# A change to a kernel

A Trainium2 kernel in Tile. Each change is traced through the code before it is run; then its result is given, and at the end why.

## The inputs

From the reference program:

~~~python
kernel_name = 'mk_flamingo_gated_d2_seqx_r2_d0c4ad'
~~~

The reference program's inputs, by name, type and shape:

~~~text
x: float32 [4, 1024, 1024]
ctx_2048: float32 [4, 1024, 1024]
g_xattn: float32 [2]
g_ffn: float32 [2]
L0_ffn_weight: float32 [1024, 1024]
L0_ffn_norm_weight: float32 [1024]
L1_ffn_router_w: float32 [1024, 8]
L1_ffn_Wa: float32 [8, 1024, 128]
L1_ffn_Wb: float32 [8, 128, 1024]
~~~

## The kernel

This version passes the check below. Parts that the changes do not touch are left out, as marked.

~~~python
import math
from contextlib import ExitStack
import concourse.bass as bass
import concourse.tile as tile
from concourse import bass_isa, mybir
from concourse.ap import dram_disjoint_views
from concourse.masks import make_identity, make_upper_triangular
from concourse._compat import with_exitstack
F32 = mybir.dt.float32
BF16 = mybir.dt.bfloat16
I32 = mybir.dt.int32
U32 = mybir.dt.uint32
AF = mybir.ActivationFunctionType
ALU = mybir.AluOpType
AX = mybir.AxisListType
RED = bass_isa.ReduceOp
PSUM = bass.MemoryType.PSUM
DRAM = bass.MemoryType.DRAM
P = 128
D = 1024
NB = D // P
HALF = 512
NE = 8
TOP_K = 2
NC = 2 * NE
# ... lines 26 to 28 left out
W_COL, K_COL, B_COL, XW = D, D + 2, D + 3, D + 4
# ... lines 30 to 32 left out
W_EPS = 1e-6
# ... lines 34 to 56 left out
):
    nc = tc.nc
    B, S, _ = x.shape
    NT = B * S // P
    TPB = S // P
    xr = x.rearrange("b (t p) d -> (b t) p d", p=P)
    mr = media.rearrange("b (t p) d -> (b t) p d", p=P)
    vr = values.rearrange("(t p) d -> t p d", p=P)
    const = ctx.enter_context(tc.tile_pool(name="const", bufs=1))
    small = ctx.enter_context(tc.tile_pool(name="small", bufs=3))
    dram = ctx.enter_context(tc.tile_pool(name="dram", bufs=1, space=DRAM))
    ident = const.tile([P, P], F32, name="ident")
    make_identity(nc, ident)
# ... lines 70 to 73 left out
    half_c = const.tile([P, 1], F32, name="half_c")
    nc.gpsimd.memset(half_c, 0.5)
    halves_c = const.tile([P, NB], F32, name="halves_c")
# ... lines 77 to 85 left out
    wb_sb = const.tile([P, NE, D], F32, name="wb_sb")
    gamma_sb = wb_sb[:, NE // 2, :]
    nc.sync.dma_start(gamma_sb, gamma.partition_broadcast(P))
    mean_all = const.tile([P, NT], F32, name="mean_all")
    a_all = const.tile([P, NT], F32, name="a_all")
    amax_all = const.tile([P, NT], F32, name="amax_all")
    flat16 = wb_sb.rearrange("p e d -> p (e d)").bitcast(BF16)
    w0T = flat16[:, 0 : NB * D].rearrange("p (k d) -> p k d", k=NB)
    q16, qT16 = (flat16[:, i * D : (i + 1) * D] for i in (12, 13))
    w_scale = const.tile([P, 1], F32, name="w_scale")
    NTOK = NT * P
# ... lines 97 to 101 left out
    EARLY = 12
    assert EARLY <= ((NT - LATE) * P - (NE - 1) * (P - 1)) // P
# ... lines 104 to 107 left out
    x1_dram = [dram.tile([P, D], F32, name=f"x1_{t}", tag=f"x1_{t}") for t in range(NT)]
    def power(dst, src, exponent):
        nc.gpsimd.tensor_tensor(dst, src, exponent, ALU.pow)
# ... lines 111 to 123 left out
    def normalize(dst, src, mv, rstd, name, scale=1.0):
        if scale != 1.0:
            k = small.tile([P, 1], F32, tag="lnk", name=f"lnk_{name}")
            nc.vector.tensor_scalar(k, rstd, scale, None, ALU.mult)
        else:
            k = rstd
        nb = small.tile([P, 1], F32, tag="lnb", name=f"lnb_{name}")
        nc.vector.tensor_scalar(nb, mv[:, 0:1], k, -1.0, ALU.mult, ALU.mult)
        nc.scalar.activation(dst, src, AF.Identity, bias=nb, scale=k)
    def cols(k):
        return slice(k * P, (k + 1) * P)
    with ExitStack() as s1:
        w1 = s1.enter_context(tc.tile_pool(name="w1", bufs=2))
        wqp = s1.enter_context(tc.tile_pool(name="wqp", bufs=4))
        ps_t = s1.enter_context(tc.tile_pool(name="ps_t", bufs=2, space=PSUM))
# ... lines 139 to 146 stand in the diff
            return wb_sb[:, 7, :]
        class Fp8:
            def tiny(self, name):
                return small.tile(
                    [P, NB], F32, tag=f"{name}{self.name[0]}", name=f"{name}_{self.name}"
                )
            def add(self, sizes, src, up=None):
                name = self.name
                k16 = w1.tile([P, D], BF16, tag="k16", name=f"k16_{name}")
                if up is None:
                    nc.vector.tensor_scalar(k16, sizes, FP8_LIFT, FP8_FLOOR, ALU.mult, ALU.max)
                    y = src
                    nc.vector.tensor_tensor(y, src, k16, ALU.add)
                else:
                    y = w1.tile([P, D], F32, tag="y", name=f"y8_{name}")
                    for k in range(NB):
                        nc.vector.tensor_scalar(
                            k16[:, cols(k)], sizes[:, cols(k)], self.lift[:, k : k + 1],
                            FP8_FLOOR, ALU.mult, ALU.max,
                        )
                    for k in range(NB):
                        nc.vector.scalar_tensor_tensor(
                            y[:, cols(k)], src[:, cols(k)], up[:, k : k + 1],
                            k16[:, cols(k)], ALU.mult, ALU.add,
                        )
                self.q = w1.tile([P, D], BF16, tag=f"q{name[0]}", name=f"q8_{name}")
                nc.vector.tensor_tensor(self.q, y, k16, ALU.subtract)
            def spread_out(self, src, scale, bias=None):
                name = self.name
                self.y = w1.tile([P, D], F32, tag="y", name=f"y8_{name}")
                for k in range(NB):
                    if bias is None:
                        nc.scalar.activation(
                            self.y[:, cols(k)], src[:, cols(k)], AF.Copy, scale=scale[:, k : k + 1]
                        )
                    else:
                        nc.scalar.activation(
                            self.y[:, cols(k)], src[:, cols(k)], AF.Identity,
                            bias=bias[:, k : k + 1], scale=scale[:, k : k + 1],
# ... lines 186 to 203 stand in the diff
                nc.vector.tensor_reduce(
# ... lines 205 to 215 stand in the diff
                if not self.scaled:
                    self.lift = self.tiny("lift")
                    nc.vector.tensor_scalar(self.lift, self.up, FP8_LIFT, None, ALU.mult)
                self.down = self.tiny("down")
                nc.gpsimd.tensor_scalar(self.down, safe, 1.0 / FP8_MAX, None, ALU.mult)
            def magnitude(self):
                self.size = w1.tile([P, D], BF16, tag="sizew", name=f"size_{self.name}")
                nc.scalar.activation(self.size, self.c, AF.Abs)
            def scale(self):
                self.spread_out(self.c, self.up)
            def round(self):
                if self.scaled:
                    self.add(self.size, self.y)
                else:
# ... lines 230 to 238 stand in the diff
            def load(self):
                self.x = w1.tile([P, D], F32, tag="x", name=f"x_{self.t}", bufs=6)
                nc.sync.dma_start(self.x, xr[self.t])
            def sum(self):
                self.tot = small.tile([P, 1], F32, tag="tota", name=f"tot_a{self.t}")
                nc.scalar.activation(junk(), self.x, AF.Copy, accum_out=self.tot)
            def mean(self):
                self.mu = small.tile([P, 1], F32, tag="mua", name=f"mu_a{self.t}")
# ... lines 247 to 253 stand in the diff
            def variance(self):
                ve = small.tile([P, 1], F32, tag="vea", name=f"ve_a{self.t}")
                nc.vector.tensor_scalar(ve, self.tot2, 1.0 / D, LN_EPS, ALU.mult, ALU.add)
                self.rstd = small.tile([P, 1], F32, tag="rstda", name=f"rstd_a{self.t}")
                power(self.rstd, ve, neg_half)
            def range(self):
                sqmax = self.tiny("sqmax")
                nc.vector.tensor_reduce(
                    sqmax, self.sq.rearrange("p (b k) -> p b k", k=P), AX.X, ALU.max
                )
                self.amax = self.tiny("amax")
                power(self.amax, sqmax, halves_c)
                nc.gpsimd.tensor_scalar(
                    self.amax, self.amax, self.rstd, ACT_EPS, ALU.mult, ALU.max
                )
            def scales(self):
                inv = self.tiny("inv")
                nc.vector.reciprocal(inv, self.amax)
                self.up, self.off, self.down = (self.tiny(n) for n in ("up", "off", "down"))
                nc.gpsimd.tensor_scalar(self.up, inv, FP8_MAX, self.rstd, ALU.mult, ALU.mult)
                nc.gpsimd.tensor_scalar(self.off, self.up, self.mu, -1.0, ALU.mult, ALU.mult)
                nc.gpsimd.tensor_scalar(self.down, self.amax, 1.0 / FP8_MAX, None, ALU.mult)
            def scale(self):
                self.spread_out(self.x, self.up, self.off)
            def round(self):
                self.add(self.size, self.y)
            def restore(self):
                self.hd = w1.tile([P, NB, P], F32, tag="hd", name=f"hd_{self.t}")
                self.dequantize(self.hd)
            def transpose(self):
                self.pt = []
                for g in range(2):
                    pt = ps_t.tile([P, 4, P], F32, tag="pt", name=f"ptx_{self.t}_{g}")
                    for j in range(4):
                        nc.tensor.transpose(pt[:, j, :], self.hd[:, 4 * g + j, :], ident)
                    self.pt.append(pt)
            def take(self):
                self.hT = w1.tile([P, NB, P], F32, tag="hT", name=f"hT_{self.t}")
                for g in range(2):
                    nc.scalar.copy(self.hT[:, 4 * g : 4 * g + 4, :], self.pt[g])
            def product(self, hf):
                if hf == 0:
                    self.pm = ps_m.tile([P, D], F32, tag="mm", name=f"mm_{self.t}")
                wq = wqs[self.t // TPB, hf]
                for k in range(NB):
                    nc.tensor.matmul(
                        self.pm[:, hf * HALF : (hf + 1) * HALF], self.hT[:, k, :], wq[:, k, :],
                        start=(k == 0), stop=(k == NB - 1),
                    )
            def residual(self):
                t = self.t
                self.x1 = w1.tile([P, D], F32, tag="x1", name=f"x1s_{t}")
                tot = small.tile([P, 1], F32, tag="totr", name=f"tot_r{t}")
                nc.vector.scalar_tensor_tensor(
                    self.x1, self.pm, tg_x0, self.x, ALU.mult, ALU.add, accum_out=tot
                )
# ... lines 310 to 318 stand in the diff
                )
            def factor(self):
                t = self.t
                va = small.tile([P, 1], F32, tag="va", name=f"va_{t}")
                nc.vector.tensor_scalar(
                    va, self.tot3, (1.0 + RMS_EPS) / D, RMS_EPS * LN_EPS, ALU.mult, ALU.add
                )
                power(a_all[:, t : t + 1], va, neg_half)
            def extreme(self):
                t, a = self.t, a_all[:, self.t : self.t + 1]
                um = small.tile([P, 1], F32, tag="um", name=f"um_{t}")
                nc.vector.tensor_tensor_reduce(
                    wb_sb[:, 5, :], self.sq1, gamma_2, 1.0, 0.0, ALU.mult, ALU.max, um
# ... lines 332 to 339 stand in the diff
        def load_linear(hf):
            w = wqp.tile([P, NH, D], F32, tag="wq", name=f"w0_{hf}")
            nc.sync.dma_start(
                w, w_t[hf * HALF : (hf + 1) * HALF, :].rearrange("(j p) o -> p j o", p=P)
            )
            raw.extend(w[:, j, :] for j in range(NH))
        def ternary_sum(j):
            nc.scalar.activation(junk(), raw[j], AF.Abs, accum_out=part[:, j : j + 1])
        def ternary_scale():
            tot = small.tile([P, 1], F32, tag="wtot", name="wtot", bufs=1)
            nc.vector.tensor_reduce(tot, part, AX.X, ALU.add)
            tot_all = small.tile([P, 1], F32, tag="wtota", name="wtota", bufs=1)
            nc.gpsimd.partition_all_reduce(tot_all, tot, P, RED.add)
            nc.vector.tensor_scalar(
                w_scale, tot_all, 1.0 / (D * D), SCALE_EPS, ALU.mult, ALU.max
            )
            nc.vector.reciprocal(w_inv, w_scale)
        def ternary_block(j):
            w = raw[j]
            nc.vector.tensor_scalar(w, w, w_inv, 1.0, ALU.mult, ALU.min)
            nc.vector.tensor_scalar(w, w, -1.0, MAGIC, ALU.max, ALU.add)
            nc.scalar.activation(w0T[:, j, :], w, AF.Identity, bias=neg_magic)
        rows = [Rows(t) for t in range(NT)]
# ... lines 363 to 481 stand in the diff
            rows[NT - 1].extreme()
    rowmax = small.tile([P, 1], F32, tag="rowmax", name="rowmax", bufs=1)
    nc.vector.tensor_reduce(rowmax, amax_all, AX.X, ALU.max)
    power(rowmax, rowmax, half_c)
    a_scale = const.tile([P, 1], F32, name="a_scale")
    nc.gpsimd.partition_all_reduce(a_scale, rowmax, P, RED.max)
    nc.vector.tensor_scalar(a_scale, a_scale, SCALE_EPS, None, ALU.max)
    to_q = const.tile([P, 1], F32, name="to_q")
    nc.vector.reciprocal(to_q, a_scale)
    nc.vector.tensor_scalar(to_q, to_q, QP, None, ALU.mult)
    aq_all = const.tile([P, NT], F32, name="aq_all")
    nc.vector.tensor_scalar(aq_all, a_all, to_q, None, ALU.mult)
    f0_scale = const.tile([P, 1], F32, name="f0_scale")
    nc.vector.tensor_scalar(f0_scale, a_scale, 1.0 / QP, w_scale, ALU.mult, ALU.mult)
    nc.vector.tensor_tensor(f0_scale, f0_scale, tg_f0, ALU.mult)
    before = const.tile([P, P], BF16, name="before")
    make_upper_triangular(nc, before, float(APART), diag=False)
# ... lines 499 to 505 left out
    token = const.tile([P, NT], I32, name="token")
    nc.gpsimd.iota(token, pattern=[[P, NT]], base=0, channel_multiplier=1)
    seen = const.tile([P, NC], BF16, name="seen")
    nc.gpsimd.memset(seen, 0.0)
    wts = ctx.enter_context(tc.tile_pool(name="wts", bufs=1))
    wa_sb = wts.tile([P, NE, NB, P], F32, name="wa_sb")
    wr_sb = wts.tile([P, NB, NE], F32, name="wr_sb")
    eT_x = wts.tile([P, 2 * 4, XW], F32, name="eT_x")
    eT_all = [
        eT_x[:, 4 * i : 4 * i + 4, :].rearrange("p i m -> p (i m)")[:, 0 : 4 * D].rearrange(
            "p (i k j) -> p i k j", i=4, k=NB
# ... lines 517 to 519 left out
    w2 = ctx.enter_context(tc.tile_pool(name="w2", bufs=2))
    ps_s = ctx.enter_context(tc.tile_pool(name="ps_s", bufs=2, space=PSUM))
    ps_t = ctx.enter_context(tc.tile_pool(name="ps_t2", bufs=1, space=PSUM))
    ps_v = ctx.enter_context(tc.tile_pool(name="ps_v", bufs=2, space=PSUM))
    ps_a = ctx.enter_context(tc.tile_pool(name="ps_a", bufs=1, space=PSUM))
# ... lines 525 to 529 left out
    zero = w2.tile([P, XW], F32, tag="x", name="zero", bufs=6)
# ... lines 531 to 535 left out
    def late(t):
        return int(t >= NT - LATE)
    xs, kvs, qs, vTs = {}, {}, {}, {}
    def load_rows(t):
        xs[t] = w2.tile([P, XW], F32, tag="x", name=f"y_{t}", bufs=6)
        nc.sync.dma_start(xs[t][:, 0:D], x1_dram[t])
    def load_keys(t):
        kvs[t] = w2.tile([P, D], F32, tag="kv", name=f"kv_{t}")
        nc.sync.dma_start(kvs[t], mr[t])
    def load_values(t):
        vTs[t] = w2.tile([P, NB, P], F32, tag="vT", name=f"vT_{t}")
# ... lines 547 to 551 left out
    def halves(hf):
        return slice(hf * HALF, (hf + 1) * HALF)
    class BitLinear:
        def __init__(self, t):
            self.t, self.x = t, xs[t][:, 0:D]
        def scale(self):
            t = self.t
            self.u = wb_sb[:, 5, :]
            nc.vector.scalar_tensor_tensor(
                self.u, self.x, mean_all[:, t : t + 1], gamma_sb, ALU.subtract, ALU.mult
            )
# ... lines 563 to 571 left out
        def transpose(self):
            self.pt = ps_t.tile([P, NB, P], BF16, tag="pt", name=f"ptq_{self.t}")
            for k in range(NB):
                nc.tensor.transpose(self.pt[:, k, :], self.q[:, k * P : (k + 1) * P], ident16)
            self.qT = qT16.rearrange("p (k j) -> p k j", k=NB)
            nc.scalar.copy(self.qT, self.pt)
        def product(self, hf):
            cols = halves(hf)
            po = ps_a.tile([P, HALF], F32, tag="acc", name=f"f0_{self.t}_{hf}")
            for k in range(NB):
                nc.tensor.matmul(
                    po, self.qT[:, k, :], w0T[:, k, cols],
                    start=(k == 0), stop=(k == NB - 1),
                )
            self.po = po
        def add(self, hf):
            cols = halves(hf)
            nc.vector.scalar_tensor_tensor(
                self.x[:, cols], self.po, f0_scale, self.x[:, cols], ALU.mult, ALU.add
# ... lines 591 to 600 left out
        def queries(self):
            t = self.t
            qs[t] = w2.tile([P, D], F32, tag="q", name=f"q_{t}")
            nc.scalar.activation(qs[t], self.x, AF.Identity, bias=self.nb, scale=self.k)
    class Softmax:
        def __init__(self, t, mb):
            self.t, self.mb, self.name = t, mb, f"{t}_{mb}"
        def scores(self):
# ... lines 609 to 616 left out
            nc.vector.tensor_reduce(nmax, sc, AX.X, ALU.max, negate=True)
            self.rden = small.tile([P, 1], F32, tag="rden", name=f"rden_{self.name}")
            self.e = w2.tile([P, D], F32, tag="e", name=f"e_{self.name}", bufs=3)
# ... lines 620 to 623 left out
        def weights(self):
            nc.scalar.activation(self.e, self.e, AF.Copy, scale=self.rden)
        def turn(self):
            t, hf, j = self.t, self.mb // 4, self.mb % 4
            if j == 0:
                sq = w2.tile([P, 4, XW], F32, tag="sq", name=f"sq_{t}_{hf}")
                sqs[t] = sq.rearrange("p i m -> p (i m)")[:, 0 : 4 * D].rearrange(
                    "p (q k j b) -> p q k j b", q=4, k=NB, j=4
                )
            sq = sqs[t]
            nc.vector.transpose(
                sq[:, :, :, j, :], self.e.rearrange("p (k q a) -> p q k a", k=NB, q=4)
            )
            if j == 3:
                eT = eT_all[hf]
                for i in range(4):
                    for q in range(4):
                        nc.sync.dma_start(
                            eT[32 * q : 32 * q + 32, i, :, :],
                            sq[32 * i : 32 * i + 32, q, :, :, :].rearrange(
# ... lines 644 to 646 left out
                eTs[t, hf] = eT
        def cross(self):
            t, j = self.t, self.mb % 4
            if j == 0:
                eT = w2.tile([P, 4, XW], F32, tag="sq", name=f"eT_{t}")
                eTs[t, 1] = eT.rearrange("p i m -> p (i m)")[:, 0 : 4 * D].rearrange(
                    "p (k m) -> p k m", k=NB
                )
            eT = eTs[t, 1].rearrange("p k (j m) -> p k j m", j=4)
            pts = [
                pool.tile([P, 4, P], F32, tag=tag, name=f"pt_e_{self.name}_{tag}")
                for pool, tag in ((ps_t, "pt"), (ps_a, "acc"))
            ]
            for g, pt in enumerate(pts):
                for i in range(4):
                    k = 4 * g + i
                    nc.tensor.transpose(pt[:, i, :], self.e[:, k * P : (k + 1) * P], ident)
            nc.scalar.copy(eT[:, 0:4, j, :], pts[0])
            nc.vector.tensor_copy(eT[:, 4:8, j, :], pts[1])
    def crossed(t, mb):
        return t == NT - 1 and mb >= 4
    sqs, eTs, avs = {}, {}, {}
    def attend(t, hf, piece):
        if piece == 0:
            avs[t] = ps_v.tile([P, HALF], F32, tag="av", name=f"av_{t}_{hf}")
        eT, po = eTs[t, hf], avs[t]
        for k in (2 * piece, 2 * piece + 1):
            if crossed(t, 4 * hf):
# ... lines 675 to 678 left out
            nc.tensor.matmul(
                out_ap, vTs[t][:, k, :], weights, start=(k == 0), stop=(k == NB - 1)
            )
    def attended(t, hf):
        cols, x = halves(hf), xs[t]
        nc.vector.scalar_tensor_tensor(
            x[:, cols], avs[t], tg_x1, x[:, cols], ALU.mult, ALU.add
        )
    class Route:
        def __init__(self, t):
            self.t, self.x = t, xs[t]
        def moments(self):
# ... lines 691 to 700 left out
            power(self.nrm, self.nrm, half_c)
# ... lines 702 to 704 left out
        def normalize(self):
# ... lines 706 to 708 left out
            self.h = w2.tile([P, D], F32, tag="h", name=f"hm_{t}", bufs=1)
            nc.scalar.activation(
                self.h, self.x[:, 0:D], AF.Identity, bias=nb, scale=self.rstd
            )
        def transpose(self, g):
            if g == 0:
                self.hT = w2.tile([P, NB, P], F32, tag="mT", name=f"hmT_{self.t}", bufs=1)
            self.pt = ps_t.tile([P, 4, P], F32, tag="pt", name=f"pt_hmT_{self.t}_{g}")
            for j in range(4):
                k = 4 * g + j
                nc.tensor.transpose(
                    self.pt[:, j, :], self.h[:, k * P : (k + 1) * P], ident
                )
        def take(self, g):
            nc.scalar.copy(self.hT[:, 4 * g : 4 * g + 4, :], self.pt)
        def logits(self):
            self.pr = ps_a.tile([P, NE], F32, tag="acc", name=f"pr_{self.t}")
            for k in range(NB):
                nc.tensor.matmul(
                    self.pr, self.hT[:, k, :], wr_sb[:, k, :],
                    start=(k == 0), stop=(k == NB - 1),
                )
        def softmax(self):
# ... lines 732 to 736 left out
            nc.vector.tensor_reduce(lmax, lg, AX.X, ALU.max, negate=True)
# ... lines 738 to 740 left out
        def choose(self):
# ... lines 742 to 744 left out
            top = small.tile([P, 8], F32, tag="top", name=f"top_{t}")
            nc.vector.max(top, pe)
            idx = small.tile([P, 8], U32, tag="idx", name=f"idx_{t}")
            nc.vector.max_index(idx, top, pe)
# ... lines 749 to 751 left out
            nc.vector.tensor_tensor(wsum, top[:, 0:1], top[:, 1:2], ALU.add)
            nc.vector.reciprocal(wsum, wsum)
            rw = small.tile([P, 3], F32, tag="rw", name=f"rw_{t}")
            nc.vector.tensor_scalar(rw[:, 0:2], top[:, 0:2], wsum, tg_f1, ALU.mult, ALU.mult)
            nc.vector.tensor_scalar(rw[:, 2:3], top[:, 0:1], wsum, tg_f1, ALU.mult, ALU.mult)
# ... lines 757 to 778 left out
        def count(self):
            self.pk = ps_t.tile([P, NC], F32, tag="pt", name=f"pk_{self.t}")
            nc.tensor.matmul(self.pk, steps16, seen, start=True, stop=False)
            nc.tensor.matmul(self.pk, before, self.oh, start=False, stop=True)
        def enlist(self):
            t = self.t
            ahead = small.tile([P, NC], F32, tag="ahead", name=f"ahead_{t}")
            nc.vector.tensor_tensor(ahead, self.pk, self.oh, ALU.mult)
            nc.vector.tensor_tensor(seen, seen, self.oh, ALU.add)
            rank = small.tile([P, TOP_K], F32, tag="rank", name=f"rank_{t}")
            nc.vector.tensor_reduce(
                rank, ahead.rearrange("p (i e) -> p i e", i=TOP_K), AX.X, ALU.add
            )
            self.slot = small.tile([P, TOP_K], I32, tag="slot", name=f"slot_{t}")
# ... lines 793 to 804 left out
    def step(t, mb, before):
        now = Softmax(t, mb) if 0 <= t < NT else None
        lin, lin2 = lins.get(t + 1), lins.get(t + 2)
        done = t - 1 if 0 < t <= NT else None
# ... lines 809 to 825 left out
        elif mb == 1:
            if lin:
                lin.product(1)
# ... lines 829 to 832 left out
            if lin2:
                lin2.scale()
        elif mb == 2:
# ... lines 836 to 841 left out
        elif mb == 3:
# ... lines 843 to 847 left out
        elif mb == 4:
# ... lines 849 to 852 left out
        elif mb == 5:
# ... lines 854 to 858 left out
        elif mb == 6:
            if route:
                route.choose()
        elif mb == 7:
# ... lines 863 to 872 left out
        elif mb == 5 and lin2:
            lin2.transpose()
        elif mb == 6 and lin2:
            lin2.product(0)
        if before and crossed(before.t, before.mb):
            before.cross()
        if mb == 0 and 0 <= t < NT:
            load_values(t)
        if mb == 2 and t + 3 < NT:
            load_rows(t + 3)
            lins[t + 3] = BitLinear(t + 3)
        if mb == 3 and 0 <= t + 1 < NT:
# ... lines 885 to 887 left out
        elif mb == 4 and 0 < t <= NE:
            load_expert(t - 1)
        return now
    plans = ctx.enter_context(tc.tile_pool(name="plans", bufs=1))
# ... lines 892 to 907 left out
    class Plan:
# ... lines 909 to 912 left out
        def tile(self, name, rows, cols=1, dtype=F32):
            tag = f"{name}_{self.name}" if name in ("idx", "experts", "taken") else name
            return plans.tile([rows, cols], dtype, tag=tag, name=f"{name}_{self.name}")
        def measure(self):
# ... lines 917 to 922 left out
            nc.vector.tensor_scalar(u, u, MAGIC, MAGIC, ALU.add, ALU.subtract)
            if e:
                nc.vector.tensor_tensor(u[0 : e.nc, :], u[0 : e.nc, :], e.taken, ALU.subtract)
# ... lines 926 to 928 left out
        def place(self):
# ... lines 930 to 936 left out
            nc.vector.tensor_tensor(starts, ends, self.units, ALU.subtract)
            self.vals = self.tile("vals", n, 2)
            nc.vector.memset(self.vals[:, 1:2], 1.0)
            nc.vector.tensor_scalar(
                self.vals[:, 0:1], row_f[0:n, :], float(LIST), starts, ALU.mult, ALU.subtract
# ... lines 942 to 946 left out
            self.of = self.tile("of", n, self.n)
# ... lines 948 to 951 left out
            if not e:
# ... lines 953 to 955 left out
                nc.vector.tensor_scalar(
                    self.taken, ends, float(self.n), first, ALU.min, ALU.subtract
                )
        def find(self):
# ... lines 960 to 966 left out
            nc.vector.tensor_scalar(rest, row_f[0:m, :], float(NROW), None, ALU.subtract)
# ... lines 968 to 970 left out
            rows = self.tile("rows", m, dtype=I32)
            nc.vector.tensor_scalar(rows, rows_f, float(NROW), None, ALU.add)
            self.lists = w2.tile([P, P * APART], I32, tag="h", name=f"lists_{self.name}", bufs=1)
            src = list_dram if self.earlier else lists[0]
            nc.gpsimd.indirect_dma_start(
                self.lists[0:m, :], None, src[:, :], bass.IndirectOffsetOnAxis(ap=rows[:, :1], axis=0)
            )
        def list(self):
            m = self.n
            lists_f = w2.tile([P, P], F32, tag="mT", name=f"lists_f_{self.name}", bufs=1)
# ... lines 981 to 984 left out
            pl = ps_t.tile([P, m], F32, tag="pt", name=f"pl_{self.name}")
            nc.tensor.transpose(pl, lists_f, ident[0:m, 0:m])
# ... lines 987 to 992 left out
    class Unit:
# ... lines 994 to 998 left out
        def gather(self):
# ... lines 1000 to 1002 left out
            elif j < 10:
# ... lines 1004 to 1006 left out
            if place is None:
                place = w2.tile([P, XW], F32, tag="x", name=f"xg_{s}", bufs=6)
            self.x, self.to = place, place[:, 0:D]
            src = x3_parts[0][0 : (NT - LATE) * P] if self.plan is early else x3_dram
# ... lines 1011 to 1024 left out
        def normalize(self):
            self.h = w2.tile([P, D], F32, tag="kv", name=f"hg_{self.s}")
            nc.scalar.activation(
                self.h, self.x[:, 0:D], AF.Identity,
                bias=self.x[:, B_COL : B_COL + 1], scale=self.x[:, K_COL : K_COL + 1],
            )
        def transpose(self):
            s = self.s
            self.hT = w2.tile([P, NB, P], F32, tag="q", name=f"hgT_{s}")
            if self.plan is early:
                pt = ps_s.tile([P, NB, P], F32, tag="sc", name=f"pt_hg_{s}")
                pts = [pt[:, 0:4, :], pt[:, 4:8, :]]
            else:
                pts = [
                    pool.tile([P, 4, P], F32, tag=tag, name=f"pt_hg_{s}_{tag}")
                    for pool, tag in ((ps_t, "pt"), (ps_a, "acc"))
                ]
            for k in range(NB):
                nc.tensor.transpose(
                    pts[k // 4][:, k % 4, :], self.h[:, k * P : (k + 1) * P], ident
                )
            for g, pt in enumerate(pts):
                nc.scalar.copy(self.hT[:, 4 * g : 4 * g + 4, :], pt)
        def choose(self):
# ... lines 1049 to 1052 left out
            self.wa = arena["w"][:, self.s % 2, 0:D].rearrange("p (k r) -> p k r", k=NB)
# ... lines 1054 to 1058 left out
        def fetch(self):
            nc.vector.tensor_copy(
                self.wb, wb_sb[:, bass.ds(self.e, 1), :].rearrange("p o d -> p (o d)")
            )
        def down(self):
            s = self.s
            po = ps_v.tile([P, P], F32, tag="av", name=f"dn_{s}")
            for k in range(NB):
                nc.tensor.matmul(
                    po, self.wa[:, k, :], self.hT[:, k, :],
                    start=(k == 0), stop=(k == NB - 1),
# ... lines 1070 to 1072 left out
        def up(self):
            po = ps_s.tile([P, D], F32, tag="sc", name=f"up_{self.s}")
            for hf in range(2):
                nc.tensor.matmul(
                    po[:, halves(hf)], self.yT, self.wb[:, halves(hf)], start=True, stop=True
                )
            self.po = po
        def finish(self):
            s, i = self.s, self.i
            o = w2.tile([P, D], F32, tag="e", name=f"og_{s}", bufs=3)
# ... lines 1083 to 1091 left out
    def tail(before):
        t = NT - 1
        listed, last = routes[t - 2], routes[t - 1]
        before.cross()
        for name in ("w", "x"):
            arena[name] = w2.tile([P, 4, XW], F32, tag="sq", name=f"arena_{name}")
# ... lines 1098 to 1101 left out
        last.moments()
# ... lines 1103 to 1107 left out
        last.normalize()
# ... lines 1109 to 1111 left out
        last.transpose(0)
        last.take(0)
        attend(t, 0, 3)
        last.transpose(1)
        last.take(1)
        attended(t, 0)
        attend(t, 1, 0)
        last.logits()
# ... lines 1120 to 1122 left out
        last.softmax()
# ... lines 1124 to 1127 left out
        last.choose()
        us[6].gather()
        attend(t, 1, 3)
        last.classify()
# ... lines 1132 to 1135 left out
        last.count()
        last.enlist()
        last.send()
        us[1].transpose()
        us[0].down()
        routes[t].normalize()
        us[2].normalize()
    def hooks(s):
        h = [nothing] * 4
        r = routes[NT - 1]
        if s == 0:
            h[3] = lambda: (r.transpose(0), r.take(0))
        elif s == 1:
            h[1] = lambda: (r.transpose(1), r.take(1))
            h[3] = r.logits
        elif s == 2:
# ... lines 1152 to 1154 left out
        elif s == 3:
            h[1] = lambda: (r.count(), r.enlist(), r.send())
            h[2] = rest.measure
        elif s == 4:
            h[1] = rest.place
            h[3] = rest.find
        elif s == 6:
# ... lines 1162 to 1166 left out
    with tc.manual_schedule(engines=ORDERED):
        for t in range(-2, NT):
            for mb in range(NB):
                if t == NT - 1 and mb == 4:
                    early.find()
                now = step(t, mb, now)
                e = (t - NT + 2) * NB + mb - 3
                if 0 <= e < NE:
                    nc.sync.dma_start(wb_sb[:, e, :], wb[e])
                if t == NT - 1:
                    if mb == 2:
                        early.measure()
                    elif mb == 3:
                        early.place()
                    elif mb == 6:
# ... lines 1182 to 1186 left out
        for s, u in enumerate(us):
            begin, first, second, end = hooks(s)
            begin()
            ahead = min(s + 7, EARLY) if s < 7 else min(s + 14, done + 2)
            for a in us[done:ahead]:
                a.gather()
            done = max(done, min(ahead, NU))
# ... lines 1194 to 1197 left out
            if s + 1 < NU:
                us[s + 1].down()
# ... lines 1200 to 1216 left out
def kernel(**inputs):
# ... lines 1218 to 1223 left out
    m = _np.asarray(inputs["ctx_2048"]).reshape(-1, P, NB, P)
# ... lines 1225 to 1243 left out
~~~

## The check

Each version is built for the chip and then run in the instruction-level simulator with its race detector on. The run must end, and the outputs must be finite and agree with the reference within bounds. A version can fail by a data race, a semaphore race, a deadlock, NaN or inf, wrong values, a read of memory that it has not written, or a refusal by the build. The simulator fills memory that was never written with NaN and refuses most reads of bytes that still belong to an earlier tile. Tile gives a tile its slot at its first write; tiles of one tag take their slots in the order in which the code first writes them, while other ready work may be reordered; a deadlock over slots is found when the kernel is built.

## Change 1, to the kernel above

~~~diff
--- before.py
+++ after.py
@@ -139,8 +139,8 @@
         ps_m = s1.enter_context(tc.tile_pool(name="ps_m", bufs=3, space=PSUM))
         gamma_2 = wb_sb[:, 6, :]
         nc.scalar.activation(gamma_2, gamma_sb, AF.Square)
-        warm = small.tile([P, 1], F32, tag="warm", name="warm", bufs=1)
-        nc.gpsimd.partition_all_reduce(warm, half_c, P, RED.max)
+        ones_8 = w1.tile([NB, P], F32, tag="ones_8", name="ones_8", bufs=1)
+        nc.gpsimd.memset(ones_8, 1.0)
         wqs = {}
         NH = HALF // P
         def junk():
@@ -186,18 +186,23 @@
                         )
                 self.size = w1.tile([P, D], BF16, tag=f"size{name[0]}", name=f"size_{name}")
                 nc.scalar.activation(self.size, self.y, AF.Abs)
-            def dequantize(self, dst):
+            def dequantize(self, dst, shared=0):
                 for k in range(NB):
-                    nc.scalar.activation(
-                        dst[:, k, :], self.q[:, cols(k)], AF.Copy,
-                        scale=self.down[:, k : k + 1],
-                    )
+                    down = self.down[:, k : k + 1]
+                    if k < NB - shared:
+                        nc.scalar.activation(
+                            dst[:, k, :], self.q[:, cols(k)], AF.Copy, scale=down
+                        )
+                    else:
+                        nc.vector.tensor_scalar(
+                            dst[:, k, :], self.q[:, cols(k)], down, None, ALU.mult
+                        )
         class Media(Fp8):
             def __init__(self, t):
                 self.t, self.name = t, f"w{t}"
                 self.scaled = t < TPB and t % 2 == 0
             def load(self):
-                self.c = w1.tile([P, D], F32, tag="c", name=f"c_{self.t}", bufs=3)
+                self.c = w1.tile([P, D], F32, tag="c", name=f"c_{self.t}", bufs=4)
                 nc.sync.dma_start(self.c, vr[self.t])
             def range(self):
                 rmax = self.tiny("rmax")
@@ -205,11 +210,26 @@
                     rmax, self.c.rearrange("p (b k) -> p b k", k=P), AX.X, ALU.max,
                     apply_absolute_value=True,
                 )
-                self.amax = self.tiny("bmax")
-                nc.gpsimd.partition_all_reduce(self.amax, rmax, P, RED.max)
-            def scales(self):
+                if self.t > TPB:
+                    self.amax = self.tiny("bmax")
+                    nc.gpsimd.partition_all_reduce(self.amax, rmax, P, RED.max)
+                    return
+                turned = ps_t.tile([NB, P], F32, tag="pt", name=f"rmaxT_{self.t}")
+                nc.tensor.transpose(turned, rmax, ident)
+                top = small.tile([NB, 1], F32, tag="topw", name=f"top_{self.name}")
+                nc.vector.tensor_reduce(top, turned, AX.X, ALU.max)
+                spot = small.tile([NB, NB], F32, tag="spot", name=f"spot_{self.name}")
+                nc.vector.tensor_scalar(spot, ident[0:NB, 0:NB], top, None, ALU.mult)
+                self.amax = ps_t.tile([P, NB], F32, tag="pt", name=f"bmax_{self.t}")
+                nc.tensor.matmul(self.amax, ones_8, spot, start=True, stop=True)
                 safe = self.tiny("safe")
                 nc.vector.tensor_scalar(safe, self.amax, W_EPS, None, ALU.max)
+                self.safe = safe
+            def scales(self):
+                if self.t > TPB:
+                    self.safe = self.tiny("safe")
+                    nc.vector.tensor_scalar(self.safe, self.amax, W_EPS, None, ALU.max)
+                safe = self.safe
                 self.up = self.tiny("up")
                 nc.vector.reciprocal(self.up, safe)
                 nc.vector.tensor_scalar(self.up, self.up, FP8_MAX, None, ALU.mult)
@@ -230,9 +250,9 @@
                     self.add(self.size, self.c, self.up)
             def store(self):
                 b, hf, j = self.t // TPB, self.t % TPB // NH, self.t % NH
-                if j == 0:
+                if (b, hf) not in wqs:
                     wqs[b, hf] = wqp.tile([P, NB, HALF], F32, tag="wq", name=f"wq_{b}_{hf}")
-                self.dequantize(wqs[b, hf][:, :, cols(j)])
+                self.dequantize(wqs[b, hf][:, :, cols(j)], 4 if b else 1)
         class Rows(Fp8):
             def __init__(self, t):
                 self.t, self.name = t, f"x{t}"
@@ -247,7 +267,7 @@
                 nc.vector.tensor_scalar(self.mu, self.tot, 1.0 / D, None, ALU.mult)
             def square(self):
                 self.tot2 = small.tile([P, 1], F32, tag="totb", name=f"tot_b{self.t}")
-                self.sq = w1.tile([P, D], F32, tag="sqa", name=f"sq_a{self.t}")
+                self.sq = w1.tile([P, D], F32, tag="sqa", name=f"sq_a{self.t}", bufs=1)
                 nc.scalar.activation(
                     self.sq, self.x, AF.Square, bias=self.mu, scale=-1.0, accum_out=self.tot2
                 )
@@ -310,9 +330,9 @@
                 nc.sync.dma_start(x1_dram[t], self.x1)
                 self.mean1 = mean_all[:, t : t + 1]
                 nc.vector.tensor_scalar(self.mean1, tot, 1.0 / D, None, ALU.mult)
-            def spread(self, again=False):
-                self.tot3 = small.tile([P, 1], F32, tag="totc", name=f"tot_c{self.t}{again}")
-                self.sq1 = w1.tile([P, D], F32, tag="sqc", name=f"sq_c{self.t}{again}", bufs=1)
+            def spread(self):
+                self.tot3 = small.tile([P, 1], F32, tag="totc", name=f"tot_c{self.t}")
+                self.sq1 = w1.tile([P, D], F32, tag="sqc", name=f"sq_c{self.t}", bufs=1)
                 nc.scalar.activation(
                     self.sq1, self.x1, AF.Square, bias=self.mean1, scale=-1.0,
                     accum_out=self.tot3,
@@ -332,8 +352,17 @@
                 )
                 nc.vector.tensor_scalar(amax_all[:, t : t + 1], um, a, a, ALU.mult, ALU.mult)
             def reload(self):
-                self.x1 = w1.tile([P, D], F32, tag="c", name=f"x1r_{self.t}", bufs=3)
+                self.x1 = w1.tile([P, D], F32, tag="c", name=f"x1r_{self.t}", bufs=4)
                 nc.sync.dma_start(self.x1, x1_dram[self.t])
+            def late_extreme(self):
+                t, u = self.t, wb_sb[:, 5, :]
+                um = small.tile([P, 1], F32, tag="um", name=f"um_{t}")
+                nc.vector.scalar_tensor_tensor(
+                    u, self.x1, self.mean1, gamma_sb, ALU.subtract, ALU.mult
+                )
+                nc.vector.tensor_reduce(um, u, AX.X, ALU.max, apply_absolute_value=True)
+                nc.vector.tensor_scalar(um, um, a_all[:, t : t + 1], None, ALU.mult)
+                nc.vector.tensor_tensor(amax_all[:, t : t + 1], um, um, ALU.mult)
         raw = []
         part = small.tile([P, NB], F32, tag="wpart", name="wpart", bufs=1)
         w_inv = small.tile([P, 1], F32, tag="winv", name="w_inv", bufs=1)
@@ -363,119 +392,135 @@
         media_t = [Media(t) for t in range(NT)]
         def at(items, t):
             return items[t] if 0 <= t < len(items) else None
+        waiting = [r for r in rows[: NT - TPB] if r.t % 3]
         def step(t):
-            near, new, ahead, past = (at(rows, t + i) for i in (1, 2, 3, -1))
-            m, mp, mn = (at(media_t, t + TPB + i) for i in (0, -1, 2))
+            near, new, ahead, far, past, old = (at(rows, t + i) for i in (1, 2, 3, 4, -1, -2))
+            mp, m, mr, mn = (at(media_t, t + TPB + i) for i in (-1, 0, 1, 3))
             last = t - (NT - TPB)
-            rows[t].product(0)
+            if ahead:
+                ahead.mean()
+            if new:
+                new.scales()
+            if t:
+                rows[t].product(0)
+            if near:
+                near.restore()
+            if mp and t:
+                mp.store()
+            if ahead:
+                ahead.square()
             if past:
                 past.residual()
-            if near:
-                near.restore()
-            if m:
-                m.range()
-                m.magnitude()
-            if mp and t:
-                mp.store()
-            if m:
-                m.scales()
+            if mr:
+                mr.range()
             if new:
                 new.scale()
-            if m:
-                m.round()
-            if new:
-                new.round()
-            if ahead:
-                ahead.sum()
             if near:
                 near.transpose()
                 near.take()
-            rows[t].product(1)
-            if ahead:
-                ahead.mean()
-                ahead.square()
-            if past:
-                past.spread()
-                past.factor()
-                if last > 0:
-                    past.extreme()
+            if m:
+                m.scales()
+                m.round()
+            if old:
+                old.factor()
+                if old not in waiting:
+                    old.extreme()
             if ahead:
                 ahead.variance()
                 ahead.range()
-                ahead.scales()
-            again = [r for r in rows[: NT - TPB] if last >= 0 and r.t // 3 == last]
-            for r in again:
-                r.spread(True)
-                r.extreme()
-            if at(rows, t + 4):
-                rows[t + 4].load()
+            if new:
+                new.round()
+            rows[t].product(1)
+            if past:
+                past.spread()
+            if mr:
+                mr.magnitude()
+            if far:
+                far.sum()
+            if at(rows, t + 5):
+                rows[t + 5].load()
             if mn:
                 mn.load()
-            for r in rows[: NT - TPB]:
-                if r.t // 3 == last + 1:
+            if last >= 0:
+                for r in waiting[2 * last : 2 * last + 2]:
+                    r.late_extreme()
+            if last >= -1:
+                for r in waiting[2 * last + 2 : 2 * last + 4]:
                     r.reload()
             if last in (0, 1):
                 load_linear(last)
             if 1 <= last < 5:
                 ternary_sum(2 * last - 2)
                 ternary_sum(2 * last - 1)
-            if last == 5:
+            if last == 4:
                 ternary_scale()
             if 5 <= last:
                 for j in range(3 * (last - 5), min(3 * (last - 4), NB)):
                     ternary_block(j)
-        def stats(r):
-            r.sum()
-            r.mean()
-            r.square()
-            r.variance()
-            r.range()
-            r.scales()
         with tc.manual_schedule(engines=ORDERED):
             media_t[0].load()
             rows[0].load()
-            media_t[1].load()
-            media_t[2].load()
-            for r in rows[1:4]:
+            for i in (1, 2, 3):
+                media_t[i].load()
+            for r in rows[1:5]:
                 r.load()
+            media_t[0].range()
+            rows[0].sum()
+            rows[0].mean()
+            rows[0].square()
+            media_t[1].range()
             for i in range(TPB // 2):
                 m, n = media_t[2 * i : 2 * i + 2]
-                m.range()
-                if i == 0:
-                    rows[0].sum()
-                    rows[0].mean()
-                    rows[0].square()
-                n.range()
+                if i == 2:
+                    rows[1].scales()
                 n.magnitude()
                 m.scales()
                 n.scales()
                 m.scale()
-                n.round()
                 if i == 0:
                     rows[0].variance()
                     rows[0].range()
                     rows[0].scales()
-                m.round()
-                for j in (2 * i + 3, 2 * i + 4):
-                    media_t[j].load()
-                m.store()
-                if i == 0:
                     rows[0].scale()
                 elif i == 1:
-                    stats(rows[1])
+                    rows[1].sum()
+                elif i == 2:
+                    rows[1].scale()
+                else:
+                    rows[2].sum()
+                n.round()
+                if i in (1, 3):
+                    rows[(i + 1) // 2].mean()
+                    rows[(i + 1) // 2].square()
+                for j in (2 * i + 2, 2 * i + 3):
+                    if j <= TPB:
+                        media_t[j].range()
+                m.round()
+                for j in (2 * i + 4, 2 * i + 5):
+                    if j < TPB + 3:
+                        media_t[j].load()
                 n.store()
+                m.store()
                 if i == 0:
                     rows[0].round()
                     rows[0].restore()
                     rows[0].transpose()
                     rows[0].take()
+                elif i == 1:
+                    rows[1].variance()
+                    rows[1].range()
+                    rows[0].product(0)
                 elif i == 2:
-                    rows[1].scale()
                     rows[1].round()
-                    stats(rows[2])
-            media_t[TPB + 1].load()
+                else:
+                    rows[2].variance()
+                    rows[2].range()
+                    rows[3].sum()
+                    media_t[TPB].magnitude()
             for t in range(NT):
                 step(t)
+            rows[NT - 2].factor()
+            rows[NT - 2].extreme()
             rows[NT - 1].residual()
             rows[NT - 1].spread()
             rows[NT - 1].factor()
~~~

### Trace

1. The hunks in order.
- Setup: the `warm` all-reduce goes; `ones_8` [8,128] F32 (512 bytes a partition) comes in pool w1.
- `dequantize`: gains `shared`, moving the last k's to VectorE.
- Media `load`: tag "c" goes from 3 to 4 buffers.
- Media `range`/`scales`: for t <= TPB the all-reduce becomes transpose, reduce, diagonal and matmul, with two PSUM tiles of ps_t tag "pt" and new SBUF tags "topw" and "spot".
- `store`: creates the wq tile on a dict miss and passes `shared`.
- `square`: tag "sqa" goes from 2 buffers to 1.
- `spread`: loses `again`.
- `reload`: 4 buffers on "c"; `late_extreme` is new and writes wb_sb[:,5,:].
- `step` and the prelude: order rewritten, with `waiting`, `far` and `old`.

2. Sizes. `LATE` is unseen. `media_t` and `rows` have NT entries. Ternary blocks at last = 5, 6, 7 cover j = 0..7, consistent with TPB = 8, NT = 32; NB = 8 and NH = 4.

3. Is the new `range` legal and right? `nc.tensor.transpose(turned, rmax, ident)` takes [128,8] to [8,128] in PSUM. VectorE reduces it to `top` [8,1], and `spot` is diag(top). `nc.tensor.matmul(self.amax, ones_8, spot, ...)` contracts 8 partitions: out[m,n] = sum over k of spot[k,n] = top[n], broadcast to 128 partitions. `ones_8` is written by its memset beforehand. The PSUM `amax` is read only by the VectorE op that makes `safe`; GpSimd's `down` reads `safe` in SBUF, which respects the Trainium skill's PSUM rule that GpSimd cannot touch PSUM. Each `range` takes two "pt" slots and drains both within itself. ps_m at 3 x 2 banks plus 2 for ps_t makes 8.

4. Does `scales` always find `safe`? Media 8 has `self.t > TPB` false in both methods, so `range` sets it in the prelude (j = 8 at i = 3). Media 9 and later go through `amax` from the all-reduce, and `scales` makes `safe`. Both arms agree.

5. Does `store` in the order n, m work? At i = 0, j = 1 comes first, and `if (b, hf) not in wqs` makes the tile. `rows[0].product(0)` at i = 1 follows the stores of 0..3. That order holds.

6. Tag "c" with 4 slots. Media 0..3 load first; 4 and 5 load after rounds 0 and 1, 6 and 7 at i = 1, 8 and 9 at i = 2, 10 at i = 3. Step 0 loads 11 when 8, 9 and 10 are alive. Reloads begin at t = 23, two at a time, consumed one step later before the next two. It fits.

7. Tag "sqa" with one slot. Row 0 squares before the loop and `range` reads at i = 0; row 1 squares and ranges at i = 1, row 2 at i = 3; in `step`, `ahead.square` precedes `ahead.range`. One live tile each time.

8. Tag "y" in w1 (`bufs=2`, and no `bufs` on either tile call). First writers are `spread_out` and the `up` branch of `add`. Take i = 0 by hand:
- `m.scale()` with media 0: `spread_out` first writes y8_w0, slot 0, on ScalarE. Its last reader is `m.round()`.
- `rows[0].scale()`, now before the rounds: y8_x0, slot 1. Its last reader is `rows[0].round()` at the end of i = 0.
- `n.round()` with media 1: `scaled` is false for odd t, so `self.add(self.size, self.c, self.up)` allocates y8_w1, the third tile, before either earlier one has been consumed.

In the code before, `rows[0].scale()` stood after `m.round()`, so only y8_w0 and y8_w1 were alive together.

9. Can y8_w1 get a slot? It needs y8_w0 or y8_x0 released. In code order, VectorE reaches `n.round` first and both `m.round` and `rows[0].round` later, so on an ordered VectorE queue y8_w1's first write waits for work behind it. `ORDERED`'s contents are left out, so the escape by reordering needs testing too.

10. Suppose VectorE were free to run `m.round` ahead. Its last access to y8_w0 is `nc.vector.tensor_tensor(self.q, y, k16, ALU.subtract)`, which first writes q8_w0, tag "qw". Tiles of one tag are first written in code order, and q8_w1 comes earlier in that tag. q8_w1 needs y8_w1. So y8_w1 waits for y8_w0's release, which waits for q8_w0, which waits for q8_w1, which waits for y8_w1.

11. The other exit is y8_x0. `rows[0].round` needs k16_x0, third in tag "k16" with two slots. k16_w1 is held until q8_w1 is written, and k16_w0 until q8_w0 is. Both are blocked by the same cycle, so y8_x0 cannot be released either. The circle closes on every schedule; i = 2 repeats the pattern with y8_w4, y8_x1 and y8_w5.

12. The steady loop, briefly. In `step`, `new.scale` takes one "y", `m.round` another and consumes it, then `new.round` consumes the first: two alive, which fits. "x" with 6 slots: rows 0..4 plus row 5 at step 0; `past.residual` precedes each later load.

13. `late_extreme`: `waiting` is rows 1, 2, 4, 5, 7 and so on up to 22 and 23, 16 rows in all. Reloads fall at t = 23 to 30 and uses at t = 24 to 31. Row 7 has its residual at step 8, its factor at step 9 and its use at step 26. max|(x-mean)*gamma|*a squared equals the old quantity. `gamma_sb` is wb_sb[:,4,:], while w0T fills entries 0..3, so it survives.

14. "sqc" with one slot: `old.extreme` in step t reads row t-2 before `past.spread` writes row t-1. Rows 30 and 31 are finished after the loop in that same order. `ternary_scale` at last = 4 follows sums 6 and 7.

15. Space: "c" adds 4096 bytes and "sqa" gives back 4096; `ones_8` adds 512 and the small tags little. The total cannot be formed, but the growth is small.

16. Weighing. The arithmetic and the other tags hold up. The moved `rows[0].scale()` puts three live tiles into the two-slot "y" tag, and the chain through "qw" and "k16" leaves no schedule out. The forecast is a deadlock over slots, found while the kernel is built. A space refusal is only a remote alternative.

Verdict before the run: it deadlocks (chance of passing: 4 in 100).

### Result

The version deadlocked.

~~~text
DeadlockException: Deadlock detected!
Tile y8_w1_249 (needed by I-258, InstTensorScalarPtr from kernel.py::168) is waiting for a slot of tag 'y' of pool 'w1' (bufs=2); all of that tag's slots are held by y8_w0_209, y8_x0_237.
Tile c_5_299 (needed by I-300, InstDMACopy from kernel.py::206) is waiting for a slot of tag 'c' of pool 'w1' (bufs=4); all of that tag's slots are held by c_1_150, c_2_152, c_3_154, c_4_297.
Tile x_6_921 (needed by I-922, InstDMACopy from kernel.py::261) is waiting for a slot of tag 'x' of pool 'w1' (bufs=6); all of that tag's slots are held by x_0_148, x_1_156, x_2_158, x_3_160, x_4_162, x_5_786.
If the tiles on a line above must be live at the same time, raise bufs= for their tag or give some of them another tag.
  line 1285, in kernel: with _tile.TileContext(nc) as tc:
~~~

## Trying a fix

Steps 8 to 11 found it: y8_w1 waits while y8_w0 and y8_x0 hold both slots of tag 'y'; the c_5 and x_6 lines follow from the stall. Putting `n.round()` straight after `m.scale()` cures i = 0 and i = 2 without more SBUF.

~~~diff
--- before.py
+++ after.py
@@ -478,4 +478,5 @@
                 n.scales()
                 m.scale()
+                n.round()
                 if i == 0:
                     rows[0].variance()
@@ -489,5 +490,4 @@
                 else:
                     rows[2].sum()
-                n.round()
                 if i in (1, 3):
                     rows[(i + 1) // 2].mean()
~~~

The order of tag "y" becomes y8_w0, y8_w1, y8_x0, and y8_w1 is consumed inside `n.round()`, so at most two are alive; i = 2 is the same. Tags "k16", "qw", "c" and "x" then drain in code order. No buffer is added. What remains is a fault that the deadlock hid, in the new PSUM `range` or behind a left-out line; the counts recounted from the code fit, so a pass is likely. Chance of passing: 88 in 100.

The patched version passed the check.

The run confirms that the new place of `n.round()` ends the deadlock and that the check finds no second fault behind it; the patched version was not run on a chip. The patch cures the fault. It gives up placing `rows[0].scale()` and `rows[1].scale()` before `n.round()`, though both still precede `m.round()`. At i = 1 and 3 the same line moves without need. No other printed place needs the mend.

## Why change 1 failed

The case rests on Tile's rule that a tile takes its slot at its first write and that tiles of one tag are first written in code order. A third tile of a two-slot tag must therefore find a release that does not itself wait for that third tile. In the prelude of the kernel before, the row tile of tag "y" was first written only after `m.round()`, so two slots were enough.

On a chip. The build stops while the instructions are being ordered, so no program exists and nothing reaches a chip.

The trace in hindsight. Step 8 decided it, and steps 10 and 11 closed the escape by reordering; these hold. The recounts agree: media 8 to 10 are loaded in the prelude and 11 in step 0, and 3 x 2 + 2 banks make 8. The failure fits step 10's argument that reordering, left open in step 9 over the left-out `ORDERED`, gives no way out. Step 15 formed no space total; the patched version adds no buffer and passed. The patch also reorders i = 2, so its recurrence, read from the code in step 11, was never run alone.

To carry over. When a producer of a tile is moved earlier in a hand-ordered schedule, list every writer of its tag, shared helper methods included, and count the tiles alive at each first write against `bufs`; then check whether first-write order in the consumers' tags blocks any early release.
